# A change to a kernel

A Trainium2 kernel in raw Bass. Each change is traced through the code before it is run; then its result is given, and at the end why.

## The inputs

From the reference program:

~~~python
kernel_name = 'mk_flamingo_gated_d2_seqx_r8_a7bb2d'
~~~

The reference program's inputs, by name, type and shape:

~~~text
x: float32 [64, 64, 256]
ctx_2048: float32 [64, 64, 256]
g_xattn: float32 [2]
g_ffn: float32 [2]
L0_xattn_q_w: float32 [256, 2048]
L0_xattn_q_b: float32 [2048]
L0_xattn_k_w: float32 [256, 2048]
L0_xattn_k_b: float32 [2048]
L0_xattn_v_w: float32 [256, 2048]
L0_xattn_v_b: float32 [2048]
L0_xattn_ki_w: float32 [256, 2048]
L0_xattn_ki_b: float32 [2048]
L0_xattn_vi_w: float32 [256, 2048]
L0_xattn_vi_b: float32 [2048]
L0_xattn_o_w: float32 [2048, 256]
L0_xattn_o_b: float32 [256]
L0_xattn_nq_s: float32 [2048]
L0_xattn_nkt_s: float32 [2048]
L0_xattn_nki_s: float32 [2048]
L0_ffn_W: float32 [256, 256]
L0_ffn_b: float32 [256]
L0_ffn_lora_A: float32 [8, 16, 256]
L0_ffn_lora_B: float32 [8, 256, 16]
L0_ffn_gate_w: float32 [8, 256]
L0_ffn_gate_b: float32 [8]
L1_ffn_A: float32 [8, 64, 256]
L1_ffn_Bw: float32 [8, 256, 64]
L1_ffn_Wg: float32 [8, 256]
~~~

## The kernel

This version passes the check below. Parts that the changes do not touch are left out, as marked.

~~~python
from contextlib import ExitStack
import concourse.bass as bass
from concourse import mybir
F32 = mybir.dt.float32
F32R = mybir.dt.float32r
I32 = mybir.dt.int32
ALU = mybir.AluOpType
ACT = mybir.ActivationFunctionType
AXX = mybir.AxisListType.X
P = 128
BATCH, SEQ, D = 64, 64, 256
H, HD = 16, 128
# ... lines 13 to 15 left out
NT = 4
GT = NT * P
NG = BATCH * SEQ // GT
# ... lines 19 to 29 left out
class Signal:
    def __init__(self, sem, per):
        self.sem, self.per = sem, per
    def count(self, g, i):
        return g * self.per + (i + 1)
    def wait(self, eng, g, i):
        if not isinstance(g, int) or self.count(g, i) > 0:
            eng.wait_ge(self.sem, self.count(g, i))
class Chain:
    def __init__(self, eng, sem):
        self.eng, self.sem, self.base, self.n = eng, sem, 0, 0
# ... lines 41 to 45 left out
    def wait(self):
        self.eng.wait_ge(self.sem, self.base + self.n)
    def link(self, ins):
        self.mark(ins)
        self.wait()
# ... lines 51 to 53 left out
def rsqrt_newton(dve, chain, y, t, v, steps):
    for _ in range(steps):
# ... lines 56 to 58 left out
def moments(dve, chain, moment, var_eps, stats):
    for t in range(NT):
        chain.mark(dve.bn_aggr(moment[:, t, :], stats[:, t, :]))
    chain.wait()
    chain.link(dve.tensor_scalar(var_eps, moment[:, :, 1], LN_EPS, None, ALU.add))
def is_body(b, n):
    return isinstance(b, int) and b == n
# ... lines 66 to 72 left out
PREP_USES = 2 + 2 * 10
# ... lines 74 to 81 left out
def layers(nc, stack, x, ctx, g_xattn, g_ffn, q_w, q_b, ki_w, ki_b, vi_w, vi_b, o_w, o_b, nq_s, nki_s,
           lora_w, b0, lora_a, lora_b, gate_w, gate_b, exp_a, exp_b, wg1, out, v_dram, o_dram, c_dram):
    x_t = x.rearrange("b s d -> (b s) d").rearrange("(g t p) d -> g p t d", g=NG, p=P)
    c_t = ctx.rearrange("b s d -> (b s) d").rearrange("(g t p) d -> g p t d", g=NG, p=P)
    c_pairs = ctx.rearrange("(g q t b) s d -> t q g b s d", g=NG, q=2, t=2)
    out_t = out.rearrange("b s d -> (b s) d").rearrange("(g t p) d -> g p t d", g=NG, p=P)
    def sb(name, shape, dt=F32):
        return stack.enter_context(nc.sbuf_tensor(name, shape, dt))
    def both(name, shape):
        return sb(name + "_hi", shape, F32R), sb(name + "_lo", shape, F32R)
    def sem(name):
        return stack.enter_context(nc.semaphore(name))
# ... lines 94 to 145 left out
        gram_j = early.enter_context(nc.sbuf_tensor("gram_j", [P, 2, D], F32))
# ... lines 147 to 174 left out
    with ExitStack() as early:
        xa = early.enter_context(nc.sbuf_tensor("xa", [P, NT, C0], F32))
        xg = early.enter_context(nc.sbuf_tensor("xg", [P, NT, C0], F32))
        xgt = (early.enter_context(nc.sbuf_tensor("xgt_hi", [P, GT], F32R)),
               early.enter_context(nc.sbuf_tensor("xgt_lo", [P, GT], F32R)))
    with ExitStack() as early:
        hmt = (early.enter_context(nc.sbuf_tensor("hmt_hi", [P, 2, CT1, P], F32R)),
               early.enter_context(nc.sbuf_tensor("hmt_lo", [P, 2, CT1, P], F32R)))
# ... lines 183 to 201 left out
    banks = [stack.enter_context(nc.psum_tensor(f"bank{i}", [P, 512], F32)) for i in range(8)]
    o_ps, pj_ps, at_ps, pv_ps, side = banks[0:2], banks[2:4], banks[4], banks[5], banks[6:8]
# ... lines 204 to 213 left out
    s_wlo = {"dve": sem("s_wlo_dve"), "pool": sem("s_wlo_pool")}
    s_prep = sem("s_prep")
    s_prepev = sem("s_prepev")
# ... lines 217 to 239 left out
    tr_read = signal("tr_read", NT)
    gr_full = signal("gr_full", NT)
    gr_read = signal("gr_read", 2 * NT)
    diag_ready = signal("diag_ready", 1)
    rk_full = signal("rk_full", 1)
    rr_ready = signal("rr_ready", 1)
# ... lines 246 to 262 left out
    xn1_ready = signal("xn1_ready", 1)
    xn2_ready = signal("xn2_ready", 1)
    xn3_ready = signal("xn3_ready", 1)
    xn_half = [sem(f"xn{n}_half") for n in (1, 2, 3)]
    xt1_full = signal("xt1_full", 2)
    xt1_hi_ready = signal("xt1_hi_ready", 2)
    xt1_ready = signal("xt1_ready", 2)
    xa_full = signal("xa_full", 2)
    xa_ready = signal("xa_ready", 2)
    lg0_ready = signal("lg0_ready", 2)
    gap_ready = signal("gap_ready", 1)
    gexp_ready = signal("gexp_ready", 1)
    xg_ready = signal("xg_ready", 1)
    xg_full = signal("xg_full", 1)
    xgt_hi_ready = signal("xgt_hi_ready", 1)
    xgt_ready = signal("xgt_ready", 1)
    lora_full = signal("lora_full", 2)
    x2_ready = signal("x2_ready", 2)
    cin2_in = signal("cin2_in", 16)
    cs_kept = signal("cs_kept", 16)
    ctf_in = signal("ctf_in", 16)
    csum_ready = signal("csum_ready", 1)
    x2c_ready = signal("x2c_ready", 1)
    aff_full = signal("aff_full", B_NT)
    th_ready = signal("th_ready", B_NT)
    att_full = signal("att_full", 2)
    x3_ready = signal("x3_ready", 2)
    xt3_full = signal("xt3_full", 2)
    xt3_hi_ready = signal("xt3_hi_ready", 2)
    xt3_ready = signal("xt3_ready", 2)
    lg_full = signal("lg_full", 2)
    lg1_read = signal("lg1_read", 2)
    lg1_ready = signal("lg1_ready", 1)
    ex1_ready = signal("ex1_ready", 1)
    h_full = signal("h_full", NT)
    hm_ready = signal("hm_ready", NT)
    hm_full = signal("hm_full", NT)
    hmt_hi_ready = signal("hmt_hi_ready", NT)
    hmt_ready = signal("hmt_ready", NT)
    y_full = signal("y_full", 2)
    y_ready = signal("y_ready", 2)
    out_sent = signal("out_sent", 16)
    MIXTURE = [*(("xt1", j, "S", xt1_ready) for j in range(2)), *(("xa", j, "S", lg0_ready) for j in range(2))]
    CONTEXT = [*(("aff", j, "S", th_ready) for j in range(B_NT)), *(("att", j, "S", x3_ready) for j in range(2))]
    CHOICE = [*(("xt3", j, "T", xt3_ready) for j in range(2)), *(("lg", j, "T", lg1_read) for j in range(2))]
    EXPERTS = [("h", 0, "T", hm_ready), ("h", 1, "T", hm_ready), ("hm", 0, "T", hmt_ready), ("hm", 1, "T", hmt_ready),
               ("h", 2, "T", hm_ready), ("h", 3, "T", hm_ready), ("y", 0, "T", y_ready),
               ("hm", 2, "T", hmt_ready), ("hm", 3, "T", hmt_ready), ("y", 1, "T", y_ready)]
    SIDE = [*CHOICE, *EXPERTS, *MIXTURE,
            *(("tr", t, "N", tr_read) for t in range(NT)), ("xg", 0, "S", xgt_ready),
            ("gr", 0, "N", gr_read), ("gr", 1, "N", gr_read), ("lora", 0, "S", x2_ready),
            ("gr", 2, "N", gr_read), ("gr", 3, "N", gr_read), ("lora", 1, "S", x2_ready),
            *(("gr", n, "N", gr_read) for n in range(4, 2 * NT)), *CONTEXT,
            *(("late", u, "W", late_lo) for u in range(7)), ("rk", 0, "N", rr_ready)]
    GROUP = {"N": 1, "S": -1, "T": -2, "W": 0}
    def parts_of(b):
        if 1 < b < NG - 1:
            return "TSN"
# ... lines 321 to 327 stand in the diff
                HOME[name, i, b + GROUP[part]] = banks[bank], newest[bank]
                newest[bank], count = (read, b + GROUP[part], i), count + 1
    LAST, NEXT = NG - 1, NG - 2
    newest[0], newest[1] = (x1_ready, LAST, 0), (x1_ready, LAST, 1)
    newest[2], newest[3] = (pj_read, LAST, 3 * H - 2), (pj_read, LAST, 3 * H - 1)
    newest[4], newest[5] = (l_ready, LAST, H - 1), (ao_ready, LAST, H - 1)
    END = [(NEXT, CHOICE[0:2], (6, 7)), (NEXT, CHOICE[2:4], (6, 7)),
           (NEXT, [("h", t, "T", hm_ready) for t in range(NT)], (2, 3, 4, 5)),
           (LAST, MIXTURE, (6, 7, 0, 1)),
           (NEXT, [("hm", t, "T", hmt_ready) for t in range(NT)], (2, 3, 4, 5)),
           (LAST, [("lora", j, "S", x2_ready) for j in range(2)], (6, 7)), (LAST, [("xg", 0, "S", xgt_ready)], (0,)),
           (LAST, CONTEXT, (1, 0, 6, 7, 2, 3, 4, 5, 1, 0)), (NEXT, [("y", j, "T", y_ready) for j in range(2)], (6, 7)),
           (LAST, CHOICE, (2, 3, 4, 5)), (LAST, [("h", t, "T", hm_ready) for t in range(NT)], (1, 0, 6, 7)),
           (LAST, [("hm", t, "T", hmt_ready) for t in range(NT)], (2, 3, 4, 5)),
           (LAST, [("y", j, "T", y_ready) for j in range(2)], (1, 0))]
    for g, uses, where in END:
        for (name, i, _, read), bank in zip(uses, where):
            HOME[name, i, g] = banks[bank], newest[bank]
            newest[bank] = (read, g, i)
    def bank_of(name, i, g):
        return HOME[name, i, g][0]
    def tokens(g):
        return xin if g == LAST else x2
    def chosen(g, t):
        return v_sb[:, t // 2, 2 * (t % 2):2 * (t % 2) + 2, :].rearrange("p a n -> p (a n)") if g >= NEXT else hm[:, t % 2, :]
    def turned_rows(g, t):
        if g >= NEXT:
            return [v["q"][:, 0, t * C1:(t + 1) * C1].rearrange("p (k n) -> p k n", k=CT1) for v in (w_hi, w_lo)]
        return [v[:, t % 2, :, :] for v in hmt]
    def token_major(bank):
        return bank[:, :].rearrange("p (t c n) -> p t c n", t=2, c=DC)
    def feature_major(buf, i):
        return buf[:, :, 2 * i * P:2 * (i + 1) * P].rearrange("p c (t n) -> p t c n", t=2)
    def live(b, h):
        return 0 <= b - (h < 0) < NG
    late_uses = [
        ([(raw_w0[:, o, c * P:(c + 1) * P], P, c * D + o * P) for c in range(DC) for o in range(2)],
         [(0, DC * D, [t[:, :, :].rearrange("p c d -> p (c d)") for t in w0t])]),
        ([(raw_a0[:, c * P:(c + 1) * P], P, c * C0) for c in range(DC)]
         + [(raw_g[:, w, c * P:(c + 1) * P], E0, DC * C0 + (w * DC + c) * E0) for w in range(2) for c in range(DC)],
         [(c * C0, C0, [t[:, c, 0:C0] for t in a0t]) for c in range(DC)]
         + [(DC * C0 + c * E0, E0, [t[:, c, C0:C0 + E0] for t in a0t]) for c in range(DC)]
         + [(DC * C0 + DC * E0, DC * E1, [t[:, :, :].rearrange("p c e -> p (c e)") for t in g1t])]),
        ([(raw_b0[:, o, :, :].rearrange("p e r -> p (e r)"), P, o * P) for o in range(2)],
         [(0, D, [t[:, :] for t in b0t])]),
        *[([(raw_a1[:, r, c * P:(c + 1) * P], P, r * P) for r in range(CT1)],
           [(0, C1, [t[:, c, :] for t in a1t])]) for c in range(DC)],
        *[([(raw_b1[:, o, 2 * k:2 * k + 2, :].rearrange("p e r -> p (e r)"), P, (k - k0) * D + o * P)
            for k in (k0, k0 + 1) for o in range(2)],
           [(0, 2 * D, [t[:, k0:k0 + 2, :].rearrange("p k d -> p (k d)") for t in b1t])])
          for k0 in range(0, CT1, 2)],
    ]
    TURN_AT = {(7, "d"): 0, (7, "e"): 1, (8, "b"): 2, (8, "c"): 3}
    GRAM_AT = {(9, "b"): 0, (9, "d"): 1, (10, "b"): 2, (10, "d"): 3}
    CHOICE_AT = {"xn3": (0, "a"), ("xt3", 0): (1, "b"), ("xt3", 1): (1, "c"), ("lg", 0): (1, "e"), ("lg", 1): (2, "b"),
                 "choice": (2, "b"), "ex1": (2, "c"), "scale": (2, "d")}
    AT = {"x2 moments": (10, "a"), "x2 variances": (10, "e"), "x2 scales": (11, "a"), "xn2": (11, "e"),
          ("aff", 0): (12, "b"), ("aff", 1): (12, "d"), ("aff", 2): (13, "b"), ("aff", 3): (13, "d"),
# ... lines 386 to 396 left out
    def place(b, h, p):
        return (h + H if b == NG else h, p)
# ... lines 399 to 412 left out
    def _(sp):
        def view(t, g):
            return t[g] if isinstance(g, int) else t[bass.ds(g, 1)].rearrange("g p t d -> p (g t) d")
        def load_inputs(g):
            gr_read.wait(sp, g - 1, 2 * NT - 1)
# ... lines 418 to 437 left out
        def fetch_outputs(b, p):
            sp.wait_ge(o_full.sem, o_full.count(b, 2 * p - 3))
            if is_body(b, 1):
# ... lines 441 to 458 left out
        def keep_context(g):
            dst = turned_view(g)
            sp.wait_ge(tr_read.sem, tr_read.count(g, NT - 1))
            sp.dma_start(dst, cs[:, :, :].rearrange("p c n -> p (c n)")).then_inc(cs_kept.sem, 16)
        def load_context(g):
            if is_body(g, 0):
# ... lines 465 to 472 left out
        def load_residual(g):
            x2_ready.wait(sp, g - 1, 1)
# ... lines 475 to 481 left out
        def body(b):
            for h in range(1, H, 2):
# ... lines 484 to 486 left out
                elif not is_body(b, NG - 1):
                    fetch_values(b, (h + 3 - H) // 2, h)
                if h == 7 and not is_body(b, 1):
                    store(b - 2)
                if h == 9 and not is_body(b, NG - 1):
# ... lines 492 to 494 left out
                if h == 13 and b + 2 < NG:
# ... lines 496 to 534 left out
        for b in range(2, NG - 1):
            body(b)
        body(NG - 1)
# ... lines 538 to 540 left out
        out_sent.wait(sp, LAST, 31)
    @block.gpsimd
    def _(pool):
# ... lines 544 to 548 left out
        for i in POOL_LOWS:
            n, c = "qk"[i // 2], i % 2
            pool.wait_ge(s_whi, i + 1)
            pool.tensor_tensor(w_lo[n][:, c, :], raw[i][:, :], w_hi[n][:, c, :].bitcast(F32),
                               ALU.subtract).then_inc(s_wlo["pool"], 1)
# ... lines 554 to 575 left out
        def body(b):
            with_mixture_bias(b - 1)
            with_context_sum(b - 1)
            if not is_body(b, NG):
# ... lines 580 to 582 left out
        for b in range(2, NG - 1):
            body(b)
        body(NG - 1)
        body(NG)
    @block.scalar
    def _(act):
# ... lines 589 to 594 left out
        def value_high(p):
            if p == 0:
                act.wait_ge(s_vraw, 16)
            if p >= 2:
                act.wait_ge(pj_full.sem, pj_full.count(0, 3 * (2 * p - 3) + 1))
                act.wait_ge(s_vkept[p % 2], 16 * (p // 2))
            act.activation(v_half(sv, p, 0), vraw[:, :, 2 * p * HD:2 * (p + 1) * HD], ACT.Copy).then_inc(s_vhi, 1)
# ... lines 602 to 614 left out
        def transposed(g, t):
            act.wait_ge(tr_full.sem, tr_full.count(g, t))
            if t == 0:
                cs_kept.wait(act, g - 1, 15)
            b = bank_of("tr", t, g)
            act.activation(xs[:, :, t * P:(t + 1) * P], b[:, 0:D].rearrange("p (c n) -> p c n", c=DC), ACT.Copy)
            act.activation(cs[:, :, t * P:(t + 1) * P],
                           b[:, D:2 * D].rearrange("p (c n) -> p c n", c=DC), ACT.Copy).then_inc(tr_read.sem, 1)
        def split_context(g):
            act.wait_ge(tr_read.sem, tr_read.count(g, NT - 1))
            pj_full.wait(act, g - 1, 3 * (H - 1) + 1)
            act.activation(ct_hi[:, :, :], cs[:, :, :], ACT.Copy).then_inc(split_hi.sem, 1)
        def split_tokens(g):
            pj_full.wait(act, g - 1, 3 * (H - 1) + 2)
            act.activation(xt_hi[:, :, :], xs[:, :, :], ACT.Copy).then_inc(split_hi.sem, 1)
# ... lines 630 to 642 left out
        def project(g, h, j):
            act.wait_ge(pj_full.sem, pj_full.count(g, 3 * h + j))
            bank = pj_ps[(3 * h + j) % 2]
            if j == 0:
                act.activation(k_sb[:, h % 2, :], bank[:, :], ACT.Identity,
                               bias=vecs[:, 3 * H + h:3 * H + h + 1]).then_inc(pj_read.sem, 1)
            elif j == 1:
                t = 2 * (h % 2)
                act.activation(v_sb[:, (h // 2) % 2, t:t + 2, :],
                               bank[:, :].rearrange("p (t n) -> p t n", t=2), ACT.Copy).then_inc(pj_read.sem, 1)
            else:
                act.activation(q_sb[:, :], bank[:, :], ACT.Identity, scale=qscale[:, h:h + 1],
                               bias=qbias[:, h:h + 1]).then_inc(pj_read.sem, 1)
# ... lines 656 to 700 left out
        def share(b, h, p):
# ... lines 702 to 731 left out
                        affinity(s, 2 * t)
                        affinity(s, 2 * t + 1)
            if "N" in parts:
                if at == (6, "e"):
                    normalise(n)
                if at in TURN_AT:
                    transposed(n, TURN_AT[at])
            if "W" in parts:
                if p == "a" and h % 2 == 0 and 2 <= h // 2 + 1 < PAIRS:
                    value_high(h // 2 + 1)
                if p == "c" and h % 2:
                    output_high((h - 1) // 2)
                if at in LATE_AT:
                    late_high(LATE_AT[at])
        def step(b, h):
            main = live(b, h)
            share(b, h, "a")
            if live(b, h - ATT_LAG):
                attn_hi(b, h - ATT_LAG)
            if main:
                project(b, h, 0)
            share(b, h, "b")
            if live(b, h - TURN_LAG):
                prob_copy(b, h - TURN_LAG)
            share(b, h, "c")
            if live(b, h - 1):
                exps(b, h - 1)
            if main:
                project(b, h, 1)
                if h == H - 1 and not is_body(b, NG - 1):
                    split_context(b + 1)
            share(b, h, "d")
            if main:
                project(b, h, 2)
                if h == H - 1 and not is_body(b, NG - 1):
                    split_tokens(b + 1)
            share(b, h, "e")
        def end():
            later_normalise(LAST, 0, xres, xn1_ready, (2, 3))
            for j in range(2):
                turned(LAST, "xt1", j, xt1_full, x2t[0], xt1_hi_ready)
            for t in range(NT):
                expert_high(NEXT, t)
            gate_exp(LAST)
            gated_high(LAST)
            later_normalise(LAST, 1, tokens(LAST), xn2_ready, (2, 3))
            for j in range(B_NT):
                affinity(LAST, j)
            later_normalise(LAST, 2, tokens(LAST), xn3_ready, (2, 3))
            for j in range(2):
                turned(LAST, "xt3", j, xt3_full, x2t[0], xt3_hi_ready)
            expert_exp(LAST)
            for t in range(NT):
                expert_high(LAST, t)
        high_part(0)
        high_part(1)
        normalise(0)
        high_part(2)
# ... lines 790 to 802 stand in the diff
            step(0, h)
        for h in range(H):
            step(1, h)
        for b in range(2, NG - 1):
            for h in range(H):
                step(b, h)
        for h in range(H):
            step(LAST, h)
        for h in range(ATT_LAG):
            step(NG, h)
        end()
    @block.tensor
    def _(pe):
        use = [0]
        def prep_bank():
            if use[0] >= PREP_BANKS:
                pe.wait_ge(s_prepev, use[0] - PREP_BANKS + 1)
            use[0] += 1
            return banks[(use[0] - 1) % PREP_BANKS]
        def turn_weight(n):
            for c in range(DC):
                i = 2 * n + c
                if i > 0:
                    pe.wait_ge(s_raw[i], 16)
                for f in range(4):
                    if i == 0 and f == 0:
                        pe.wait_ge(s_first, 16)
                    if i == 0 and f == 2:
                        pe.wait_ge(s_raw[0], 16)
                    b = prep_bank()
                    for j in range(4):
                        h = 4 * f + j
                        last = pe.transpose(b[:, j * P:(j + 1) * P], raw[i][:, h * P:(h + 1) * P], ident[:, :])
                    last.then_inc(s_prep, 1)
        def gram_matrix(n):
            pe.wait_ge(s_prepev, 2 + 10 * n + 8)
            for c in range(DC):
                b = prep_bank()
                for h in range(H):
                    last = pe.matmul(b[:, c * P:D + 1], wt[:, h, c * P:(c + 1) * P], wt[:, h, c * P:D + 1],
                                     start=h == 0, stop=h == H - 1)
                last.then_inc(s_prep, 1)
        def take(name, j, g):
            bank, before = HOME[name, j, g]
            if before is not None:
                read, group, i = before
                read.wait(pe, group, i)
            return bank
        def transposes(b, t):
            g, dst = b + 1, take("tr", t, b + 1)
            if t == 0:
                pe.wait_ge(xn_ready.sem, xn_ready.count(g, 0))
                pe.wait_ge(cin_in.sem, cin_in.count(g, 63))
                split_lo.wait(pe, g - 1, 1)
            for n, src in enumerate((xin, cin)):
                for c in range(DC):
                    last = pe.transpose(dst[:, (2 * n + c) * P:(2 * n + c + 1) * P], src[:, t, c * P:(c + 1) * P],
                                        ident[:, :])
            last.then_inc(tr_full.sem, 1)
        def gram_products(b, t):
            g = b + 1
            pe.wait_ge(tr_read.sem, tr_read.count(g, t))
            for n, src in enumerate((xs, cs)):
                dst = take("gr", 2 * t + n, g)
                for c in range(DC):
                    last = pe.matmul(dst[:, c * P:D + 1], src[:, c, t * P:(t + 1) * P],
                                     gram[:, n, c, c * P:D + 1], start=c == 0, stop=c == DC - 1)
            last.then_inc(gr_full.sem, 1)
        def norms(b):
            dst = take("rk", 0, b + 1)
            pe.wait_ge(diag_ready.sem, diag_ready.count(b + 1, 0))
            pe.matmul(dst[:, :], ones[:, :], diag[:, :, :].rearrange("p t n -> p (t n)"),
                      start=True, stop=True).then_inc(rk_full.sem, 1)
        def prob_transpose(g, h):
            pe.wait_ge(p_ready.sem, p_ready.count(g, h))
            ao_ready.wait(pe, g, h - 1)
# ... lines 879 to 892 left out
        def scores(g, h):
            pe.wait_ge(pj_read.sem, pj_read.count(g, 3 * h + 2))
            l_ready.wait(pe, g, h - 1)
# ... lines 896 to 901 left out
        def output(g, h):
            p = (h % H) // 2
            if is_body(g, 1 if h < 0 else 0):
# ... lines 905 to 908 left out
            for t in range(NT):
                if h == 0 and t % 2 == 0:
                    x1_ready.wait(pe, g - 1, t // 2)
# ... lines 912 to 916 left out
        def bank_for(g, u):
            pj_read.wait(pe, g, u - 2)
            return pj_ps[u % 2]
        def values(g, h):
            b, p = bank_for(g, 3 * h + 1), h // 2
            if is_body(g, 0):
# ... lines 923 to 932 left out
        def project(g, h, j):
            b = bank_for(g, 3 * h + j)
            n, hi, lo = ("k", ct_hi, ct_lo) if j == 0 else ("q", xt_hi, xt_lo)
            if h == 0:
                pe.wait_ge(split_lo.sem, split_lo.count(g, j // 2))
            cols = slice(h * HD, (h + 1) * HD)
            for c in range(DC):
                last = three(pe, b[:, :], (w_hi[n][:, c, cols], w_lo[n][:, c, cols]), (hi[:, c, :], lo[:, c, :]),
                             start=c == 0, stop=c == DC - 1)
            last.then_inc(pj_full.sem, 1)
# ... lines 943 to 1048 left out
        def share(b, h, p):
            s, e, parts, at, when = b - 1, b - 2, parts_of(b), place(b, h, p), LAST_AT if b == LAST else AT
            choice_share(b, at)
            if "T" in parts:
                if at == (2, "e"):
                    expert_rows(e, 0)
                if at == (3, "b"):
                    expert_rows(e, 1)
                if at == (3, "c"):
                    expert_turned(e, 0)
                if at == (3, "d"):
                    expert_turned(e, 1)
                if at == (3, "e"):
                    expert_rows(e, 2)
                if at == (4, "b"):
                    expert_rows(e, 3)
                if at == (4, "c"):
                    expert_out(e, 0)
                if at == (4, "d"):
                    expert_turned(e, 2)
                if at == (4, "e"):
                    expert_turned(e, 3)
                if at == (5, "b"):
                    expert_out(e, 1)
            if "S" in parts:
                if at == (6, "c"):
                    pe.wait_ge(xn1_ready.sem, xn1_ready.count(s, 0))
                    turned(s, "xt1", 0, xn, xt1_full)
                if at == (6, "d"):
                    turned(s, "xt1", 1, xn, xt1_full)
                if at == (7, "b"):
                    mixture_rows(s, 0)
                if at == (7, "c"):
                    mixture_rows(s, 1)
                if at == (8, "e"):
                    gated_rows(s)
                if at == (9, "c"):
                    mixture(s, 0)
                if at == (9, "e"):
                    mixture(s, 1)
                for t in range(NT):
                    if at == when["aff", t]:
                        affinity(s, t)
                for j in range(2):
                    if at == when["att", j]:
                        second_attention(s, j)
            if "N" in parts:
                if at in TURN_AT:
                    transposes(b, TURN_AT[at])
                if at in GRAM_AT:
                    gram_products(b, GRAM_AT[at])
                if at == (15, "e"):
                    norms(b)
            if "W" in parts and at in LATE_AT:
                late_turned(LATE_AT[at])
        def step(b, h):
            main = live(b, h)
            if live(b, h - OUT_LAG):
                output(b, h - OUT_LAG)
# ... lines 1108 to 1129 stand in the diff
            share(b, h, "e")
        def awake(bank, n):
            for _ in range(n):
                pe.matmul(bank[:, :], w0t[0][:, 0, 0:P], w0t[0][:, :, :].rearrange("p c d -> p (c d)"),
                          start=True, stop=True)
        def end():
            for t in range(NT):
                expert_rows(NEXT, t)
            pe.wait_ge(scales[0].sem, scales[0].count(LAST, 0))
            awake(take("xt1", 0, LAST), 3)
            pe.wait_ge(xn_half[0], 1)
            turned(LAST, "xt1", 0, xn, xt1_full)
            pe.wait_ge(xn1_ready.sem, xn1_ready.count(LAST, 0))
            turned(LAST, "xt1", 1, xn, xt1_full)
            awake(take("xa", 0, LAST), 4)
            for j in range(2):
                mixture_rows(LAST, j)
            for t in range(NT):
                expert_turned(NEXT, t)
            dst = [take("lora", j, LAST) for j in range(2)]
            for t in range(NT):
                mixture_base(dst[t // 2], t)
            gated_rows(LAST)
            awake(take("aff", 0, LAST), 5)
            pe.wait_ge(xgt_ready.sem, xgt_ready.count(LAST, 0))
            for t in range(NT):
                last = mixture_lora(dst[t // 2], t)
                if t % 2:
                    last.then_inc(lora_full.sem, 1)
            awake(take("aff", 0, LAST), 4)
            pe.wait_ge(x2_ready.sem, x2_ready.count(LAST, 1))
            awake(take("aff", 0, LAST), 14)
            pe.wait_ge(scales[1].sem, scales[1].count(LAST, 0))
            awake(take("aff", 0, LAST), 3)
            for t in range(NT):
                affinity(LAST, t)
            for j in range(2):
                second_attention(LAST, j)
            for j in range(2):
                expert_out(NEXT, j)
            pe.wait_ge(scales[2].sem, scales[2].count(LAST, 0))
            awake(take("xt3", 0, LAST), 3)
            pe.wait_ge(xn_half[2], 1)
            turned(LAST, "xt3", 0, xn, xt3_full)
            pe.wait_ge(xn3_ready.sem, xn3_ready.count(LAST, 0))
            turned(LAST, "xt3", 1, xn, xt3_full)
            awake(take("lg", 0, LAST), 4)
            for j in range(2):
                gate_logits(LAST, j)
            for t in range(NT):
                expert_rows(LAST, t)
            expert_turned(LAST, 0)
            expert_turned(LAST, 1)
            expert_out(LAST, 0, (0,))
            expert_turned(LAST, 2)
            expert_out(LAST, 0, (1,))
            expert_turned(LAST, 3)
            expert_out(LAST, 1)
        pe.wait_ge(s_ident, IDENT_READY)
        pe.wait_ge(s_vec, 80)
        pe.transpose(prep_bank()[:, 0:5 * H], vrow[:, :], ident[0:5 * H, 0:5 * H]).then_inc(s_prep, 1)
        pe.wait_ge(s_ones, 1)
        pe.wait_ge(s_chain, BSQ_READY)
        pe.matmul(prep_bank()[:, 0:2 * H], ones[:, :], bsq[:, :, :].rearrange("p n h -> p (n h)"),
                  start=True, stop=True).then_inc(s_prep, 1)
        turn_weight(0)
        gram_matrix(0)
        turn_weight(1)
# ... lines 1198 to 1208 stand in the diff
            step(0, h)
        for h in range(H):
            step(1, h)
        for b in range(2, NG - 1):
            for h in range(H):
                step(b, h)
        for h in range(H):
            step(LAST, h)
        for h in range(OUT_LAG):
            step(NG, h)
        end()
    @block.vector
    def _(dve):
        chain = Chain(dve, s_chain)
        use = [0]
        def prepared():
            use[0] += 1
            dve.wait_ge(s_prep, use[0])
            return banks[(use[0] - 1) % PREP_BANKS]
        def weight_copies(n):
            v = (0, 3)[n] * H
            dve.tensor_copy(wt[:, :, D:D + 1], vecs[:, v:v + H].unsqueeze(2))
            for c in range(DC):
                for f in range(4):
                    dve.tensor_copy(wt[:, 4 * f:4 * f + 4, c * P:(c + 1) * P],
                                    prepared()[:, :].rearrange("p (h n) -> p h n", h=4)).then_inc(s_prepev, 1)
        def low_part(i):
            n, c = "qk"[i // 2], i % 2
            dve.wait_ge(s_whi, i + 1)
            dve.tensor_tensor(w_lo[n][:, c, :], raw[i][:, :], w_hi[n][:, c, :].bitcast(F32),
                              ALU.subtract).then_inc(s_wlo["dve"], 1)
        def value_low(p):
            dve.wait_ge(s_vhi, p + 1)
            dve.tensor_tensor(v_half(sv, p, 1), vraw[:, :, 2 * p * HD:2 * (p + 1) * HD],
                              v_half(sv, p, 0).bitcast(F32), ALU.subtract).then_inc(s_vlo, 1)
        def output_low(p):
            dve.wait_ge(s_ohi, p + 1)
            dve.tensor_tensor(v_half(so, p, 1), oraw[:, 2 * p:2 * p + 2, :], v_half(so, p, 0).bitcast(F32),
                              ALU.subtract).then_inc(s_olo, 1)
        def gram_copies(n):
            b = prepared()
            dve.tensor_copy(gram[:, n, 0, 0:P], b[:, 0:P])
            dve.tensor_scalar(gram[:, n, 0, P:D + 1], b[:, P:D + 1], 2.0, None, ALU.mult).then_inc(s_prepev, 1)
            b = prepared()
            dve.tensor_copy(gram[:, n, 1, P:D], b[:, P:D])
            dve.tensor_scalar(gram[:, n, 1, D:D + 1], b[:, D:D + 1], 2.0, None, ALU.mult).then_inc(s_prepev, 1)
        def tile_stats(g):
            dve.wait_ge(xin_in.sem, xin_in.count(g, 15))
            for t in range(NT):
                chain.mark(dve.bn_stats(stats[:, t, :], xin[:, t, :]))
        def tile_variances():
            chain.wait()
            moments(dve, chain, moment, var_eps[:, :], stats)
            rsqrt_guess(dve, chain, rstd[:, :], nt_t[:, :], var_eps[:, :])
        def tile_scales():
            rsqrt_newton(dve, chain, rstd[:, :], nt_t[:, :], var_eps[:, :], 3)
            dve.scalar_tensor_tensor(out=shift[:, :], in0=moment[:, :, 0], scalar=-1.0, in1=rstd[:, :],
# ... lines 1266 to 1271 stand in the diff
                                         ALU.add, sums[:, n * NT + t:n * NT + t + 1]).then_inc(gr_read.sem, 1)
        def square_norms(g):
            dve.wait_ge(gr_read.sem, gr_read.count(g, 2 * NT - 1))
            for n in range(2):
                half = slice(n * NT, (n + 1) * NT)
                chain.mark(dve.tensor_scalar(sums_b[:, half], sums[:, half], beta[:, n:n + 1],
                                             1.0 / INNER, ALU.add, ALU.mult))
            chain.wait()
            chain.link(dve.tensor_scalar(sums_b[:, :], sums_b[:, :], RMS_EPS, None, ALU.add))
            rsqrt_guess(dve, chain, rqk[:, :], nqk_t[:, :], sums_b[:, :])
            rsqrt_newton(dve, chain, rqk[:, :], nqk_t[:, :], sums_b[:, :], 1)
        def norm_factors():
            rsqrt_newton(dve, chain, rqk[:, :], nqk_t[:, :], sums_b[:, :], 2)
            for t in range(NT):
                last = dve.tensor_scalar(diag[:, t, :], ident[:, :], rqk[:, NT + t:NT + t + 1], None, ALU.mult)
            last.then_inc(diag_ready.sem, 1)
        def score_factors(g):
            dve.wait_ge(rk_full.sem, rk_full.count(g, 0))
            b = bank_of("rk", 0, g)
            for t in range(NT):
                for i in range(2):
                    rows = slice(i * SEQ, (i + 1) * SEQ)
                    last = dve.tensor_scalar(rr[rows, t, :], b[rows, keys(t, i)],
                                             rqk[rows, t:t + 1], -float(HD) ** -0.5, ALU.mult, ALU.mult)
            last.then_inc(rr_ready.sem, 1)
        def split(g, n):
            lo, hi, src = ((ct_lo, ct_hi, cs), (xt_lo, xt_hi, xs))[n]
            dve.wait_ge(split_hi.sem, split_hi.count(g, n))
            dve.tensor_tensor(lo[:, :, :], src[:, :, :], hi[:, :, :].bitcast(F32),
                              ALU.subtract).then_inc(split_lo.sem, 1)
        def prob_copy(g, h):
            dve.wait_ge(pt_full.sem, pt_full.count(g, h))
            dve.tensor_copy(pt_part(1), turned_probs(1)).then_inc(pt_ready[1].sem, 1)
        def attn_lo(g, h):
            v = 4 * H + h % H
            dve.wait_ge(ao_hi_ready.sem, ao_hi_ready.count(g, h))
            dve.scalar_tensor_tensor(out=ao_lo[:, :], in0=pv_ps[:, :], scalar=vecs[:, v:v + 1],
                                     in1=ao_hi[:, :].bitcast(F32), op0=ALU.add,
                                     op1=ALU.subtract).then_inc(ao_ready.sem, 1)
        def logits(g, h):
            dve.wait_ge(qk_full.sem, qk_full.count(g, h))
            if h == 0:
                dve.wait_ge(rr_ready.sem, rr_ready.count(g, 0))
            chain.link(dve.tensor_tensor(logit[:, :, :], at_ps[:, 0:NT * SEQ].rearrange("p (t l) -> p t l", t=NT),
                                         rr[:, :, :], ALU.mult))
            dve.tensor_reduce(least[:, :], logit[:, :, :], AXX, ALU.min).then_inc(l_ready.sem, 1)
        def probabilities(g, h):
            dve.wait_ge(e_ready.sem, e_ready.count(g, h))
            chain.link(dve.reciprocal(rinv[:, :], rsum[:, :]))
            dve.tensor_tensor(prob[:, :, :], expo[:, :, :], rinv[:, :].unsqueeze(2).to_broadcast([P, NT, SEQ]),
                              ALU.mult).then_inc(p_ready.sem, 1)
        def first_residual(g, i):
            if i == 0:
                dve.wait_ge(o_full.sem, o_full.count(g, H - 1))
                dve.wait_ge(xres_ready.sem, xres_ready.count(g, 0))
            rows = xres[:, 2 * i:2 * i + 2, :].rearrange("p t d -> p (t d)")
            dve.scalar_tensor_tensor(out=rows, in0=o_ps[i][:, :], scalar=tg[:, 0:1], in1=rows,
# ... lines 1329 to 1334 left out
        def later_variances():
            chain.wait()
# ... lines 1337 to 1365 left out
        def mixture_weights(s):
# ... lines 1367 to 1372 left out
            chain.wait()
# ... lines 1374 to 1441 left out
        def share(b, h, p):
# ... lines 1443 to 1465 left out
            if "S" in parts:
# ... lines 1467 to 1492 left out
                if at == (9, "c"):
                    dve.wait_ge(x1b_ready.sem, x1b_ready.count(s, 0))
                    out_sent.wait(dve, s - 1, 15)
# ... lines 1496 to 1517 left out
            if "N" in parts:
# ... lines 1519 to 1537 left out
        def step(b, h):
            if h == 0 and not is_body(b, 0) and live(b, 0):
                split(b, 0)
# ... lines 1541 to 1545 left out
            if is_body(b, 0) and h == 1:
# ... lines 1547 to 1552 left out
            if h == 0 and not is_body(b, 0) and live(b, 0):
                split(b, 1)
# ... lines 1555 to 1567 left out
            dve.wait_ge(x1_ready.sem, x1_ready.count(LAST, 1))
            scales_at_once(LAST, 0, xres)
            for t in range(3):
                chosen_expert(NEXT, t)
            for j in range(2):
                turned_low(LAST, "xt1", j, xt1_hi_ready, xt1_ready)
            chosen_expert(NEXT, 3)
            context_sum(LAST)
            for j in range(2):
                mixture_logits(LAST, j)
            mixture_choice(LAST)
            mixture_weights(LAST)
            gated_low(LAST)
            dve.wait_ge(x1b_ready.sem, x1b_ready.count(LAST, 0))
            for j in range(2):
                residual(LAST, "lora", j, lora_full, tg[:, 2:3], xres, x2_ready)
            dve.wait_ge(x2_ready.sem, x2_ready.count(LAST, 1))
            scales_at_once(LAST, 1, x)
            for t in range(NT):
                expert_low(NEXT, t)
            dve.wait_ge(x2c_ready.sem, x2c_ready.count(LAST, 0))
            for j in range(2):
                residual(LAST, "att", j, att_full, tgh[:, 0:1], x, x3_ready)
            dve.wait_ge(x3_ready.sem, x3_ready.count(LAST, 1))
            scales_at_once(LAST, 2, x)
            for j in range(2):
                residual(NEXT, "y", j, y_full, tg[:, 3:4], x2, y_ready)
            for j in range(2):
                turned_low(LAST, "xt3", j, xt3_hi_ready, xt3_ready)
            for j in range(2):
                expert_logits(LAST, j)
            expert_choice(LAST)
            expert_scale(LAST)
            chosen_expert(LAST, 0)
            chosen_expert(LAST, 1)
            expert_low(LAST, 0)
            chosen_expert(LAST, 2)
            expert_low(LAST, 1)
            chosen_expert(LAST, 3)
            expert_low(LAST, 2)
            residual(LAST, "y", 0, y_full, tg[:, 3:4], x, y_ready)
            expert_low(LAST, 3)
            residual(LAST, "y", 1, y_full, tg[:, 3:4], x, y_ready)
        dve.tensor_copy(vecs[:, :], prepared()[:, 0:5 * H]).then_inc(s_prepev, 1)
        dve.wait_ge(s_prepev, 1)
        chain.mark(dve.tensor_tensor(bsq[:, 0, :], vecs[:, 0:H], vecs[:, 0:H], ALU.mult))
        chain.mark(dve.tensor_tensor(bsq[:, 1, :], vecs[:, 3 * H:4 * H], vecs[:, 3 * H:4 * H], ALU.mult))
        assert chain.n == BSQ_READY
        chain.link(dve.tensor_tensor(qscale[:, :], vecs[:, H:2 * H], vecs[:, 2 * H:3 * H], ALU.mult))
        chain.mark(dve.tensor_tensor(qbias[:, :], vecs[:, 0:H], qscale[:, :], ALU.mult))
        dve.tensor_reduce(beta[:, :], prepared()[:, 0:2 * H].rearrange("p (n h) -> p n h", n=2), AXX,
                          ALU.add).then_inc(s_prepev, 1)
        weight_copies(0)
        low_part(0)
        tile_stats(0)
        tile_variances()
        tile_scales()
# ... lines 1625 to 1636 stand in the diff
        square_norms(0)
        norm_factors()
        value_low(1)
        dve.wait_ge(s_tanh, 1)
        dve.wait_ge(s_bias, 48)
        dve.tensor_scalar(obias[:, :], obias[:, :], tg[:, 0:1], None, ALU.mult).then_inc(s_obias, 1)
        chain.mark(dve.tensor_scalar(bias0[:, :], bias0[:, :], tg[:, 2:3], None, ALU.mult))
        chain.link(dve.tensor_scalar(tgh[:, :], tg[:, 1:2], 0.5, None, ALU.mult))
        for h in range(H):
            if h == ATT_LAG:
                dve.wait_ge(s_ptzero, 1)
            step(0, h)
        for b in range(1, NG):
            for h in range(H):
                step(b, h)
        for h in range(ATT_LAG):
            step(NG, h)
        end()
_INS = ["x", "ctx_2048", "g_xattn", "g_ffn", "L0_xattn_q_w", "L0_xattn_q_b", "L0_xattn_ki_w", "L0_xattn_ki_b",
        "L0_xattn_vi_w", "L0_xattn_vi_b", "L0_xattn_o_w", "L0_xattn_o_b", "L0_xattn_nq_s", "L0_xattn_nki_s",
        "L0_ffn_W", "L0_ffn_b", "L0_ffn_lora_A", "L0_ffn_lora_B", "L0_ffn_gate_w", "L0_ffn_gate_b",
        "L1_ffn_A", "L1_ffn_Bw", "L1_ffn_Wg"]
def build(nc, a, out):
    v_dram = nc.dram_tensor("v_scratch", (PAIRS, P, 2 * DC * 2 * HD), F32, kind="Internal").ap()
    o_dram = nc.dram_tensor("o_scratch", (PAIRS, P, 2 * 2 * D), F32, kind="Internal").ap()
    c_dram = nc.dram_tensor("c_scratch", (NG, P, DC * GT), F32, kind="Internal").ap()
    with ExitStack() as stack:
        layers(nc, stack, a["x"], a["ctx_2048"], a["g_xattn"], a["g_ffn"],
               *(a["L0_xattn_" + n] for n in ("q_w", "q_b", "ki_w", "ki_b", "vi_w", "vi_b", "o_w", "o_b",
                                              "nq_s", "nki_s")),
               *(a["L0_ffn_" + n] for n in ("W", "b", "lora_A", "lora_B", "gate_w", "gate_b")),
               *(a["L1_ffn_" + n] for n in ("A", "Bw", "Wg")), out, v_dram, o_dram, c_dram)
def kernel(**inputs):
    import numpy as _np
    import concourse.bacc as _bacc
    from concourse import mybir as _mybir
    from concourse.bass_utils import run_bass_kernel_spmd as _run
    nc = _bacc.Bacc("TRN2", target_bir_lowering=False, num_devices=1, dynamic_dma_scratch_size=DMA_SCRATCH)
    arrays, args = {}, {}
    for name in _INS:
        a = _np.ascontiguousarray(inputs[name])
        arrays[f"in_{name}_dram"] = a
        args[name] = nc.dram_tensor(f"in_{name}_dram", a.shape, _mybir.dt.from_np(a.dtype), kind="ExternalInput").ap()
    out = nc.dram_tensor("out_dram", (BATCH, SEQ, D), F32, kind="ExternalOutput").ap()
    build(nc, args, out)
    return _run(nc, [arrays], core_ids=[0]).results[0]["out_dram"]
~~~

## The check

Each version is built for the chip and then run in the instruction-level simulator with its race detector on. The run must end, and the outputs must be finite and agree with the reference within bounds. A version can fail by a data race, a semaphore race, a deadlock, NaN or inf, wrong values, a read of memory that it has not written, or a refusal by the build. The simulator fills memory that was never written with NaN and refuses most reads of bytes that still belong to an earlier tile. The race detector takes semaphore waits and drains, with what follows from them, as order. Queue order serves between TensorE's matmuls and transposes, except in the row-tile case below; on another engine it does not order a compute instruction's write after an earlier compute instruction's read, whatever the distance. It also counts as data races, when nothing orders them, two engines on one PSUM bank and 32-partition quadrant, reads included; two matmuls from different row tiles of one tiling mode into one bank and quadrant; and two Pool instructions in which different Q7 cores both read or both write the same 16 partitions, the cores being counted from each operand's start partition. A wait on an engine's compute instruction covers its earlier compute instructions. Most reads of SBUF or PSUM bytes last written under another tensor's name are refused, padding included.

## Change 1, to the kernel above

~~~diff
--- before.py
+++ after.py
@@ -321,7 +321,13 @@
         return {-1: "N", 0: "NW", 1: "SN", NG - 1: "TS"}.get(b, "")
     HOME, count = {}, 0
     newest = [None] * 8
-    for b in range(-1, NG):
+    FIRST = [*((("tr", t, "N", tr_read), 6 + t % 2) for t in range(NT)),
+             *((("gr", n, "N", gr_read), (6, 7, 0, 1, 4, 5, 6, 7)[n]) for n in range(2 * NT)),
+             (("rk", 0, "N", rr_ready), 6)]
+    for (name, i, _, read), bank in FIRST:
+        HOME[name, i, 0] = banks[bank], newest[bank]
+        newest[bank] = read, 0, i
+    for b in range(NG):
         for name, i, part, read in SIDE:
             if part in parts_of(b):
                 bank = 6 + count % 2
@@ -790,13 +796,14 @@
         high_part(3)
         for t in range(NT):
             transposed(0, t)
+        act.wait_ge(s_wlo["pool"], 1)
+        split_context(0)
+        act.wait_ge(s_wlo["dve"], 1)
+        split_tokens(0)
+        value_high(0)
+        value_high(1)
         act.wait_ge(s_wlo["dve"], len(DVE_LOWS))
         act.wait_ge(s_wlo["pool"], len(POOL_LOWS))
-        act.wait_ge(s_prepev, PREP_USES)
-        split_context(0)
-        value_high(0)
-        split_tokens(0)
-        value_high(1)
         act.wait_ge(s_gate, 32)
         act.activation(tg[:, :], tg[:, :], ACT.Tanh).then_inc(s_tanh, 1)
         for h in range(H):
@@ -1108,22 +1115,19 @@
             if live(b, h - ATT_LAG):
                 attend(b, h - ATT_LAG)
             share(b, h, "a")
-            if main:
+            if main and (b, h) != (0, 0):
                 project(b, h, 0)
             share(b, h, "b")
+            if (b, h) == (0, 1):
+                norms(-1)
+                gr_read.wait(pe, 0, 2 * NT - 1)
             if live(b, h - 1):
                 scores(b, h - 1)
             if live(b, h - TURN_LAG):
                 prob_transpose(b, h - TURN_LAG)
-            if is_body(b, 0) and h == 0:
-                gram_products(-1, 2)
-            if is_body(b, 0) and h == 1:
-                norms(-1)
             share(b, h, "c")
             if main:
                 values(b, h)
-                if is_body(b, 0) and h == 0:
-                    gram_products(-1, 3)
             share(b, h, "d")
             if main:
                 project(b, h, 2)
@@ -1198,11 +1202,13 @@
         for t in range(NT):
             transposes(-1, t)
         gram_matrix(1)
-        pe.wait_ge(s_prepev, PREP_USES)
-        gram_products(-1, 0)
-        gram_products(-1, 1)
         pe.wait_ge(s_wlo["dve"], len(DVE_LOWS))
         pe.wait_ge(s_wlo["pool"], len(POOL_LOWS))
+        pe.wait_ge(s_prepev, PREP_USES - 1)
+        project(0, 0, 0)
+        pe.wait_ge(s_prepev, PREP_USES)
+        for t in range(NT):
+            gram_products(-1, t)
         for h in range(H):
             if h == ATT_LAG:
                 pe.wait_ge(s_ptzero, 1)
@@ -1266,6 +1272,8 @@
                                      op0=ALU.mult, op1=ALU.mult).then_inc(scales_ready.sem, 1)
         def gram_sums(g, t):
             dve.wait_ge(gr_full.sem, gr_full.count(g, t))
+            if t > 0:
+                dve.wait_ge(gr_read.sem, gr_read.count(g, 2 * t - 1))
             for n, src in enumerate((xin, cin)):
                 b = bank_of("gr", 2 * t + n, g)
                 dve.tensor_tensor_reduce(gram_j[:, n, :], b[:, 0:D], src[:, t, :], 1.0, b[:, D:D + 1], ALU.mult,
@@ -1625,12 +1633,11 @@
         gram_copies(0)
         weight_copies(1)
         low_part(3)
+        split(0, 0)
+        split(0, 1)
         gram_copies(1)
-        dve.wait_ge(s_prepev, PREP_USES)
         gram_sums(0, 0)
         gram_sums(0, 1)
-        split(0, 0)
-        split(0, 1)
         value_low(0)
         gram_sums(0, 2)
         gram_sums(0, 3)
~~~

### Trace

1. The diff, in order.
- HOME: group 0 gets a table FIRST. tr 0..3 go to banks 6,7,6,7, gr 0..7 to 6,7,0,1,4,5,6,7, rk to 6. The general loop starts at b=0 with `count` 0.
- ACT: `split_context(0)` waits for one pool low, `split_tokens(0)` for one DVE low, and the `s_prepev` wait is gone. Both value highs precede the full `s_wlo` waits.
- PE step: project(0,0,0) is skipped; norms(-1) and a wait on gr_read move before scores at (0,1); two gram_products calls go.
- PE prologue: project(0,0,0) after `PREP_USES - 1`, then four gram_products after `PREP_USES`.
- gram_sums: a wait on gr_read for t > 0.
- DVE prologue: both splits precede `gram_copies(1)`; the `s_prepev` wait goes.

2. HOME for group 0. `newest` holds None for banks 0, 1, 4, 5, so gr 2..5 take no wait. gr 0 in bank 6 waits tr_read(0,2), gr 1 in bank 7 waits tr_read(0,3). gr 6 waits gr_read(0,0), value 1; gr 7 waits gr_read(0,1), value 2; rk waits gr_read(0,6), value 7. tr 2 and tr 3 wait for tr_read of 0 and 1. Every earlier occupant in the table has a wait.

3. Do the None banks still hold preparation data? Uses number 2 + 20 = 22: vrow, bsq, eight turns, two grams, eight turns, two grams. `pe.wait_ge(s_prepev, PREP_USES)` stands before all four gram_products, so all 22 banks' contents have been copied out by DVE. That closes banks 0, 1, 4, 5 for any PREP_BANKS.

4. project(0,0,0) writes `pj_ps[0]`, bank 2, with only 21 evacuations. The one use possibly unread is index 21. PREP_BANKS is left out. Group 0's tr takes banks 6 and 7 with no wait in both versions, which fits 6 preparation banks: index 20 is then bank 2 and index 21 bank 3. The 21st increment is the first copy of `gram_copies(1)`, which reads index 20. DVE's read of bank 3 beside a PE write of bank 2 is different banks. A smaller ring of 4 or 5 puts index 21 in bank 1. This closes on the ring size inferred from the banks used.

5. Can the project wait forever? It needs split_lo 1 and prepev 21. DVE: weight_copies(1), low_part(3), split(0,0), split(0,1), gram_copies(1). split(0,0) waits split_hi 1, from ACT after transposed(0,3) and one pool low. transposed needs tr_full, which PE gives before gram_matrix(1). gram_matrix(1) waits 2+10+8 = 20, given by weight_copies(1). low_part(3) needs s_whi 4, from high_part(3), ahead of transposed on ACT. split(0,1) waits split_hi 2, which needs one DVE low, already given by low_part(0). No edge returns to project. `bank_for(0, 0)` computes count -1 and skips.

6. PE then waits for tr_read(0,t) and writes gr 0..5 freely. gr 6 needs gr_read 1 and gr 7 needs 2, both from gram_sums(0,0), which needs only gr_full 1 and the DVE prologue. gram_sums(0,2) follows value_low(0), which needs s_vhi 1; ACT's value_high(0) needs only the DMA semaphore s_vraw, whose issuer is left out and which ACT awaited before too. No cycle.

7. Added gram_sums wait: `gr_read.count(g, 2 * t - 1)` = 8g + 2t. For g=0, t=1 that is 2, t=3 gives 6; for g=7, t=3 gives 62. Before tile t exactly 8g + 2t increments were issued by the same engine. It is met, and it orders the gram_j overwrites.

8. Removed DVE wait on 22: who orders gram_sums(0,0) after all preparation? It waits gr_full 1; that matmul follows PE's wait for 22. The order survives transitively. `gram[:, 1]` is read by gram_products only after 22. project does not read gram.

9. Banks 0, 1, 4, 5 against ordinary users. Bank 4 is first written by scores(0,0) at step (0,1), after `gr_read.wait(pe, 0, 2 * NT - 1)`, value 8. Within step (0,0) PE writes bank 3 (values) and bank 2 (project 2, after pj_read 1). Step (0,1) starts with project into pj bank 3. DVE may be reading 0, 1, 4, 5, 6, 7 meanwhile: disjoint. Does attend or output touch 5, 0 or 1 before the wait? scores(0,0) itself comes after it, and attention needs probabilities from those scores. Closed.

10. norms(-1) at (0,1) waits diag_ready, from norm_factors, after gram_sums(0,3) and square_norms(0). None needs anything from step (0,1). DVE then waits s_tanh; ACT gives that after the lows and the gate DMA, before its steps. ACT's project(0,0,0) reads bank 2 at pj_full 1; the order of pj_full increments is still u = 0, 1, 2. Score factors read rk; logits wait rr_ready. Scores need no rr. No cycle.

11. Bank parity after group 0. Formerly 13 uses preceded b=0, so tr 0 of group 1 was in 7; now it is in 6. tr 0 waits rr_ready(0,0) and tr 1 waits gr_read(0,7), both long before (7,"d"). All later side uses swap 6 with 7. Body sizes are 20 at b=0, 30 at b=1, 44 for b=2..6, 31 at b=7; predecessors two places back stay the same. END's first entries take 6 and 7 after x3_ready(6,0) and (6,1) in either parity; those belong to b=7, already passed. Printed readers use bank_of. Hidden direct uses of `side`, if any, cannot be judged.

12. ACT's earlier splits. Are cs and xs ready? split_context waits tr_read 4, whose increment is on the later of each pair of copies, so xs is covered too. The narrow waits, pool 1 and DVE 1, suggest that ct and xt lie over raw weights whose lows are done first; allocations and POOL_LOWS are left out. On that reading raw's readers are: PE turns, completed before tr_full since matmuls complete in program order as the Trainium skill's TensorE page states; ACT's own high_part, ordered through s_whi and the low's increment; and the low itself. DVE's write of ct_lo follows split_hi, so inherits this order. It would break if ct_lo or xt_lo lay over raw[2] or raw[3].

13. value_high(0) and value_high(1) lose the waits on 22 and on all lows. A fault would need sv to lie over wt, still read by gram_matrix(1), or over a late raw tile. The placing of sv is left out; no printed line shows such an overlap. k_sb and v_sb are written only after pj_full, hence after gram_matrix(1) on PE.

14. Weighing. No value changes: gram products, splits and norms use the same operands, and gr matmuls begin with start at c == 0, clearing the bits of the new banks. No deadlock appears. The riskiest printed access is project(0,0,0) into bank 2, closed by the wait for 21 evacuations; gr 4 in bank 4 against scores is closed by the gr_read wait for 8. What remains is a possible race on overlaid SBUF behind the loosened ACT and DVE waits, with no printed support. The forecast is a pass.

Verdict before the run: it passes the check (chance of passing: 75 in 100).

### Result

The version passed the check. It also gave the right result on a Trainium2 chip.

## Why change 1 passed

A near version failed with a data race:

~~~text
RaceCondition: Single-core race (core 0)
WRITE(gram_j) without proper synchronization with prior op WRITE(gram_j) which is DVE instruction #58, but this WRITE is only synchronized with DVE instructions through #57.
Prior Instruction I-14372 : DVE TENSOR_TENSOR_REDUCE wait:S[gr_full]>=1 out=[dt.float32@gram_j_set:[[512, 128], [1, 256]], dt.float32@sums_set:[[8, 128], [1, 1]]] in=[dt.float32@bank6_set:[[512, 128], [1, 256]], dt.float32@xin_set:[[1024, 128], [1, 256]], dt.float32@bank6_set+256:[[512, 128], [1, 1]], 1] isa_opcode=174 verify=True op_name=TENSOR_TENSOR_REDUCE rd1_en=True subdim=0 shape=CustomDveShape.TTSS imm2=0.0 row=1 perf_max=0 stateful=False 
[cut]
~~~

From that version to this one:

~~~diff
--- before.py
+++ after.py
@@ -1273,4 +1273,6 @@
         def gram_sums(g, t):
             dve.wait_ge(gr_full.sem, gr_full.count(g, t))
+            if t > 0:
+                dve.wait_ge(gr_read.sem, gr_read.count(g, 2 * t - 1))
             for n, src in enumerate((xin, cin)):
                 b = bank_of("gr", 2 * t + n, g)
~~~

The easiest place to break was `gram_j`, which `gram_sums` rewrites for every tile. In the kernel before the change, gr uses alternated banks 6 and 7. `take` for gr 2 and gr 3 therefore waited for gr_read 1 and 2 before `gram_products` could signal tile 1, and DVE's gr_full wait carried that order. FIRST moves gr 2 to 5 to banks 0, 1, 4 and 5, where `newest` is None, so gr_full 2 no longer implies that tile 0's sums are finished.

The near version lacked the `if t > 0:` wait. Its message names two writes of `gram_j`. The prior one reads bank6 and xin after gr_full>=1, which is tile 0, n=0. The later one is likely tile 1, n=0, since the text is cut. It was synchronised only through DVE #57, not #58.

In this version `gr_read.count(g, 2 * t - 1)` gives 2, 4 and 6 for group 0. Each value is reached only when both earlier reductions of each preceding tile have completed.

The deciding rule is the stated check, confirmed by the message: outside TensorE, queue order alone does not order a compute instruction's write after an earlier compute instruction's read or write of the same bytes. The Trainium skill's VectorE page likewise says that its DRAIN is no data-visibility fence.

The trace in hindsight. The forecast was right. Step 7 decided it: the added wait orders the `gram_j` overwrites. It did not find why the wait became needed, and step 14 ranked bank 2 and bank 4 above it.

Step 4 says the "21st increment is the first copy of `gram_copies(1)`"; it rides on the first `tensor_scalar`, after the first `tensor_copy`. Step 11 says "after x3_ready(6,0) and (6,1) in either parity"; formerly that was the order for banks 6 and 7, but now bank 6 follows (6,1) and bank 7 follows (6,0), since the last of 301 uses, att 1, is in bank 6.

Step 4's ring size and steps 12 and 13's overlays rested on left-out lines. The pass settles those doubts for the simulator's check.

To carry over. When matmul outputs move to banks whose first use has no predecessor, check which scratch overwrites on the consuming engine were ordered only through the producer's wait for bank reuse, and whether a direct wait replaces it.
